# Language-model tower: attention, top-two routing and LSTM experts over steps

A Trainium2 kernel in raw Bass, and a series of changes to it. Each change is traced through the code, then its result is given.

The kernel runs STEPS steps. In each, a front of embedding, normalisation, attention and top-two routing feeds E = 8 LSTM experts of four gates, walked as NG * E = 32 units, and `run_front` interleaves the fronts of later steps with the experts of the current one. The tensor engine fills `gates`, the scalar engine applies tanh, and the vector engine forms C, H and the weighted `z32`, which the tensor engine projects and accumulates with the bias in the PSUM tensor `yp`. After a step's last expert the scalar engine copies `yp` to `yT_sb`, the tensor engine transposes it back into `yp`, the vector engine adds it into `h2`, and the sync engine stores `h2`. Hand-counted semaphores such as s_gate, s_tanh, s_h, s_z, s_y, s_yT, s_yback and s_yadd order all of this.

## The inputs

The reference program's inputs, by name, type and shape:

~~~text
x: int32 [16, 512]
L0_tok_emb_table: float32 [16, 89]
L0_tok_proj_w: float32 [528, 39]
L0_tok_proj_b: float32 [39]
L0_attn_W_qkv: float32 [128, 384]
L0_attn_b_qkv: float32 [384]
L0_attn_W_out: float32 [128, 128]
L0_attn_b_out: float32 [128]
L0_ffn_router_w: float32 [128, 8]
L0_ffn_router_b: float32 [8]
L0_ffn_Wi: float32 [8, 128, 512]
L0_ffn_Wh: float32 [8, 128, 512]
L0_ffn_b: float32 [8, 512]
L0_ffn_Wo: float32 [8, 128, 128]
L0_ffn_bo: float32 [8, 128]
~~~

## The kernel

This version passes the check below. Parts that the changes do not touch are left out, as marked.

~~~python
import concourse.bass as bass
from collections import namedtuple
from concourse import mybir
from contextlib import ExitStack
def lm_tower_kernel(nc, x_ids, frame_ids, emb_table, proj_w, proj_b, w_qkv, b_qkv, w_out, b_out,
                    router_w, router_b, wi, wh, b_lstm, wo, bo,
                    dft, vocab_col, vocab_rows, frame_rows, ident_dram, head_ones, band, parity, expert_m8, out):
    f32, f16, bf16, i32 = mybir.dt.float32, mybir.dt.float16, mybir.dt.bfloat16, mybir.dt.int32
    u16 = mybir.dt.uint16
    ALU = mybir.AluOpType
    ACT = mybir.ActivationFunctionType
    X = mybir.AxisListType.X
    P = 128
    STEPS, SEQ = x_ids.shape
    VOCAB, D_EMB = 16, 89
    D = w_out.shape[0]
    D_ENC = D - D_EMB
    NFFT, NFREQ = dft.shape[0], dft.shape[2]
    NFR = SEQ // NFFT + 1
    HEADS, DH = 8, 16
    NW = 64
    TF = SEQ - NW
    CH = TF // NW
    PAD = 8
    QB = 16
    KB = QB + 2 * PAD
    NBLK = TF // QB
    HB = NBLK // 2
    E = wi.shape[0]
    K = 2
    TILES = SEQ // P
    EPS = 1e-5
    W_SCALE, V_SCALE = 2.0 ** 6, 2.0 ** 8
    UNSCALE = 1.0 / (W_SCALE * V_SCALE)
    I, F, G, O = 0, 1, 2, 3
    ORDER = (I, G, F, O)
    HI, LO = 0, 1
    NG = 4
    Q_SCALE = 2.0 ** 4
    SP_AT = dict(ids=-16, qbd=-3, vz=1, rows=25, wrow=28)
    PE_AT = dict(emb=-10, xT=-6, qkv=-5, summary=-2, window=0, feature=6, values=12, proj=15, projT=16, x2T=19,
                 logits=21, maskT=25)
    ACT_AT = dict(h=-10, xT=-6, qkv=-5, split=-4, summary=0, window=3, pr_hi=7, feature=8, proj=15, x2T=19,
                  choice=21, maskT=25)
    DVE_AT = dict(onehot=-14, moments=-9, xn=-8, pw=-4, q_lo=-4, kv_lo=-3, v_win=-2, w_max=-1, s_max=1, s_sub=2, w_sum=3,
                  w_out=4, s_sum=5, s_norm=6, f_max=7, p_lo=8, p_T=9, f_sum=10, f_part=10, attn=13,
                  moments2=16, xn2=17, x_lo=20, choice1=21, choice2=21, weights=22)
    EARLY = 16
    LAG = 16
    MASKS_AT = 26
    YT_AT, YBACK_AT, YADD_AT = 5, 6, 7
    WT0 = 64
    XM_AT = 30
    ENC0 = 32
    ctx = ExitStack()
    with ctx:
        def sb(name, shape, dt=f32):
            return ctx.enter_context(nc.sbuf_tensor(name, shape, dt))
        def pb(name, shape, dt=f32):
            return ctx.enter_context(nc.psum_tensor(name, shape, dt))
        def sem(name):
            return ctx.enter_context(nc.semaphore(name))
# ... lines 63 to 66 left out
        C = sb("C", [P, E, K * SEQ])
        H = sb("H", [P, E, K * SEQ])
# ... lines 69 to 127 left out
        FB = pb("FB", [P, SEQ])
        FA = pb("FA", [P, 2, SEQ])
# ... lines 130 to 170 left out
        def gate_at(gate, e):
            return {I: e % 2, G: 2 + e % 2, F: 4, O: 5}[gate]
        TANH_C = gate_at(F, 0)
        NBJ = STEPS * NFR
# ... lines 175 to 177 left out
        VH, GP = VOCAB // 2, 64
# ... lines 179 to 189 left out
        SC = 384
        NSC = VH * NBJ // SC
        sq = [tmp[0:NP2, 0:2, b * SEQ:b * SEQ + SC] for b in range(2)]
        enc_dram = nc.dram_tensor("enc_scratch", (NBJ, D_ENC), f32, kind="Internal").ap()
        mask_dram = nc.dram_tensor("mask_scratch", (STEPS, K * E, SEQ), f16, kind="Internal").ap()
        mw_dram = nc.dram_tensor("mw_scratch", (STEPS, E, SEQ), f32, kind="Internal").ap()
# ... lines 196 to 249 left out
        S = {n: sem("f_" + n) for n in names.split()}
        def is_zero(b):
            return isinstance(b, int) and b == 0
        def is_one(b):
            return isinstance(b, int) and b == 1
        def run_front(front, t, s):
            if s == -1:
                front(t, 0)
                if t - LAG >= -EARLY:
                    front(t - LAG, 1)
                return
            if s == 0 and t < LAG:
                front(t + NG * E - LAG, 1)
            if 0 < s < STEPS - 1:
                front(t, s + 1)
            if s + 2 < STEPS and t >= NG * E - EARLY:
                front(t - NG * E, s + 2)
        def run_steps(step):
            for s in range(STEPS):
                step(s, s % 2, s == 0, s == STEPS - 1)
        def gates_to(s, e, g):
            if s == 0:
                return e * (NG - 1) + (g + 1 if g < 2 else NG - 1)
            return E * (NG - 1) + ((s - 1) * E + e) * NG + g + 1
        def width(s):
            return SEQ if s in (0, STEPS - 1) else K * SEQ
        def copies_to(s, e):
            n, full = (s - 1) * E + e + 1, (STEPS - 2) * E
            return 16 * (K * min(n, full) + max(0, n - full))
        def row(ap):
            return ap.rearrange("(a n) -> a n", a=1)
        def col(ap):
            return ap.rearrange("(n a) -> n a", a=1)
# ... lines 283 to 292 left out
        def _(sp):
            def load(dst, src, s):
                sp.dma_start(dst, src).then_inc(s, 16)
# ... lines 296 to 314 left out
            def front(t, b):
                B = places[min(b, 1)]
# ... lines 317 to 342 left out
                if t == SP_AT["wrow"]:
                    sp.wait_ge(S["wT"], b + 1)
                    if b:
                        sp.wait_ge(S["wout"], 16 * b)
                    load(mw_dram[b, :, :], B.wT, S["wout"])
            def sp_ids(b):
                B = places[min(b, 1)]
# ... lines 350 to 361 left out
            def mask_in(s, e):
                if e == 0:
                    sp.wait_ge(S["mout"], (s + 1) * 16)
                if e >= 2 or not is_zero(s):
                    sp.wait_ge(s_xm, s * E + e - 1)
                swapped = (s - 1) * E + e - 1
                if swapped > 0:
                    sp.wait_ge(s_h_swap, swapped)
                    sp.wait_ge(s_c_swap, swapped)
                sp.wait_ge(s_enc_out, 32)
                src = mask_dram[bass.ds(s, 1), :, :].rearrange("a (k e) t -> (a k) e t", k=K)[:, e, :]
                sp.dma_start(masks[:, e % 2, :, :], src.rearrange("(a k) t -> a k t", a=1)
                             .to_broadcast([P, K, SEQ])).then_inc(s_mask_in[e % 2], 16)
            def rows_in(s, e):
                if e == 0:
                    sp.wait_ge(S["wout"], (s + 1) * 16)
                n = s * E + e
                if n >= 2:
                    sp.wait_ge(s_z, n - 1)
                sp.dma_start(roww[:, e % 2, :], mw_dram[s, e:e + 1, :].to_broadcast([P, SEQ])) \
                    .then_inc(s_row_in[e % 2], 16)
            def copy_c(s, e):
                n = (s - 1) * E + e
                sp.wait_ge(s_c, n + 1)
                if n:
                    sp.wait_ge(s_c_swap, n)
                if s == 1:
                    sp.wait_ge(s_fill, 2 * E)
                    sp.wait_ge(S["ybo"], 1)
                    sp.wait_ge(S["wout"], 16)
                for k in range(width(s) // SEQ):
                    sp.dma_start(Cx[:, k * SEQ:(k + 1) * SEQ], C[:, e, (1 - k) * SEQ:(2 - k) * SEQ]).then_inc(s_c_copy, 16)
            def copy_h(s, e):
                n = (s - 1) * E + e
                sp.wait_ge(s_h, n + 1)
                if n:
                    sp.wait_ge(s_h_swap, n)
                if s == 1:
                    sp.wait_ge(s_fill, 2 * E)
                for k in range(width(s) // SEQ):
                    sp.dma_start(Hx[:, k * SEQ:(k + 1) * SEQ], H[:, e, (1 - k) * SEQ:(2 - k) * SEQ]).then_inc(s_h_copy, 16)
            def store(s, par):
                sp.wait_ge(s_yadd, s + 1)
                sp.wait_ge(s_enc_out, 32)
                sp.dma_start(out[bass.ds(s, 1), :, :].rearrange("a (t p) d -> p (a t) d", p=P),
                             h2[:, par, :, :]).then_inc(s_out, 16)
            def step(s, par, first, last):
                for t in range(NG * E):
                    e, g = t // NG, t % NG
                    if t == 9 and not first:
                        store(s - 1, 1 - par)
                    run_front(front, t, s)
                    if g == 0 and e < E - 1 and not first:
                        copy_c(s, e + 1)
                    elif g == 0 and e == E - 1 and not last:
                        copy_c(s + 1, 0)
                    if g == 1 and e < E - 2:
                        mask_in(s, e + 2)
                    if g == 2 and e < E - 2 and not first:
                        copy_h(s, e + 2)
                    elif g == 2 and e >= E - 2 and not last:
                        copy_h(s + 1, e + 2 - E)
                    if t in (MASKS_AT, MASKS_AT + 1) and not last:
                        mask_in(s + 1, t - MASKS_AT)
                    if g == 3 and e < E - 1:
                        rows_in(s, e + 1)
                    elif g == 3 and not last:
                        rows_in(s + 1, 0)
            for t in range(-EARLY, NG * E):
                run_front(front, t, -1)
                if t == PE_AT["values"] + 1:
                    sp.wait_ge(S["O"], 1)
                    load(wh_sb[:, :, :], wh.rearrange("e i n -> i e n"), s_wh_load)
                if t in (MASKS_AT, MASKS_AT + 1):
                    mask_in(0, t - MASKS_AT)
            rows_in(0, 0)
            run_steps(step)
            store(STEPS - 1, (STEPS - 1) % 2)
            sp.wait_ge(s_out, 16 * STEPS)
        @block.tensor
        def _(pe):
            mm = nc.tensor.matmul
            def keep_busy(n):
                for _ in range(n):
                    mm(yp[:, :], zeros[:, 0:P], zeros[:, 0:SEQ], start=True, stop=True)
            zeros = xnT[:, :].bitcast(f16)
            pe.wait_ge(s_warm, 1)
            keep_busy(9)
            pe.wait_ge(s_dft_lo, 1)
            for c in range(NSC):
                if c >= 2:
                    pe.wait_ge(s_sq, 2 * (c - 1))
                pe.wait_ge(s_oh64, 2 * (c + 1))
                for r in range(2):
# ... lines 456 to 474 left out
            def front(t, b):
                B = places[min(b, 1)]
# ... lines 477 to 494 left out
                if t == PE_AT["qkv"]:
                    pe.wait_ge(S["xnT"], b1)
                    if b >= 2:
                        pe.wait_ge(S["mrow"], b)
                        pe.wait_ge(S["wT"], b)
                    for j, dst, s in ((0, B.FA[:, 0, :], "qp"), (1, B.FA[:, 1, :], "kp"), (2, B.FB[:, :], "vp")):
                        mm(dst, wqkv_sb[:, j * D:(j + 1) * D], B.xnT[:, :], start=True, stop=True).then_inc(S[s], 1)
                if t == PE_AT["summary"]:
                    pe.wait_ge(S["pw"], b1)
                    pe.wait_ge(S["v"], b1)
                    mm(B.FB[:, :], hones[:, :], B.prod[:, :], start=True, stop=True).then_inc(S["sw"], 1)
                if t == PE_AT["window"]:
                    pe.wait_ge(S["qbd"], 64 * b1)
# ... lines 508 to 519 left out
                if t == PE_AT["feature"]:
                    pe.wait_ge(S["pf"], b1)
                    mm(B.FB[:, 0:TF], hones[:, :], B.prod[:, 0:TF], start=True, stop=True).then_inc(S["sf"], 1)
                if t == PE_AT["values"]:
                    pe.wait_ge(S["prT"], b1)
# ... lines 525 to 530 left out
                if t == PE_AT["proj"]:
                    pe.wait_ge(S["attn"], b1)
                    mm(B.FA[:, 1, :], wout_sb[:, :], B.attn[:, :], start=True, stop=True).then_inc(S["projT"], 1)
                if t == PE_AT["projT"]:
                    pe.wait_ge(S["projS"], b1)
# ... lines 536 to 555 left out
            def unit_gate(s, e, g, first):
# ... lines 557 to 559 left out
                if n > 2:
                    pe.wait_ge(s_tanh, n - 2)
                if g == 0:
                    pe.wait_ge(s_xm, s * E + e + 1)
                    if not first:
                        pe.wait_ge(s_h_swap, s * E + e - E + 1)
                rows_of = slice(gate * P, (gate + 1) * P)
                fed, other = gates[:, slot, 0:SEQ], gates[:, slot, SEQ:2 * SEQ]
                for wpart, vpart in ((HI, HI), (HI, LO), (LO, HI)):
                    last = mm(fed, wi_sb[:, e, wpart, rows_of], xm[:, e % 2, vpart, :],
                              start=(wpart == HI and vpart == HI), stop=(first and wpart == LO))
                if not first:
                    last = mm(fed, wh_sb[:, e, rows_of], H[:, e, 0:SEQ], start=False, stop=True)
                if width(s) > SEQ:
                    last = mm(other, wh_sb[:, e, rows_of], H[:, e, SEQ:2 * SEQ], start=True, stop=True)
                last.then_inc(s_gate, 1)
            def unit_y(s, e):
                pe.wait_ge(s_z, s * E + e + 1)
                mm(yp[:, :], wo_sb[:, e, :], z32[:, :], start=False, stop=(e == E - 1)).then_inc(s_y, 1)
            def y_bias(s):
                pe.wait_ge(S["wT"], s + 1)
                if s:
                    pe.wait_ge(s_yadd, s)
                mm(yp[:, :], bo_sb[WT0:WT0 + E, :], places[min(s, 1)].wT, start=True, stop=False).then_inc(S["ybo"], 1)
            def y_back(s):
                pe.wait_ge(s_yT, s + 1)
                for i in range(TILES):
                    last = nc.tensor.transpose(yp[:, i * P:(i + 1) * P], yT_sb[:, i * P:(i + 1) * P], ident[:, :])
                last.then_inc(s_yback, 1)
            def step(s, par, first, last):
                if s == 1:
                    pe.wait_ge(s_wh, 3)
                for t in range(NG * E):
                    e, g = t // NG, t % NG
                    if not first or ORDER[g] != F:
                        unit_gate(s, e, g, first)
                    if g == 1 and e == 2:
                        y_bias(s)
                        unit_y(s, 0)
                    if g == 0 and e > 2:
                        unit_y(s, e - 2)
                    elif g == 0 and e < 2 and not first:
                        unit_y(s - 1, e - 2 + E)
                    if t == YBACK_AT and not first:
                        y_back(s - 1)
                    run_front(front, t, s)
            pe.wait_ge(s_const, 16 * len(consts))
            pe.wait_ge(s_pad, 1)
            pe.wait_ge(s_prep, 3)
            def busy_ones(n):
                for _ in range(n):
                    mm(yp[:, :], identb[:, :], identb[:, :].rearrange("p (a k) -> p a k", a=1)
                       .to_broadcast([P, TILES, P]), start=True, stop=True)
            BUSY = {PE_AT["emb"]: 14, PE_AT["qkv"]: 3, PE_AT["summary"]: 18, PE_AT["window"]: 19,
                    PE_AT["feature"]: 12, PE_AT["values"]: 3, PE_AT["projT"]: 15, PE_AT["logits"]: 11,
                    PE_AT["maskT"]: 11, PE_AT["emb"] + NG * E: 13}
            busy_ones(5)
            for t in range(-EARLY, NG * E):
                run_front(front, t, -1)
                busy_ones(BUSY.get(t, 0))
            pe.wait_ge(s_wlo, 3)
            pe.wait_ge(s_wohalf, 1)
            run_steps(step)
            unit_y(STEPS - 1, E - 2)
            unit_y(STEPS - 1, E - 1)
            y_back(STEPS - 1)
        @block.scalar
        def _(act):
            A = nc.scalar.activation
            act.dma_start(dft_sb, dft.rearrange("n c f -> n (c f)")).then_inc(s_dft_in, 16)
            act.wait_ge(s_pad, 1)
            A(red[:, 0:1], kf[:, 0:1], ACT.Sqrt)
            act.wait_ge(s_dft_in, 16)
            act.wait_ge(s_dz, 1)
            A(dftz[:, HI, :, GP:NP2], dft_sb.rearrange("n (r f) -> n r f", r=2), ACT.Copy, scale=V_SCALE).then_inc(s_dft_hi, 1)
            for c in range(NSC):
                act.wait_ge(s_dft, 2 * c + 2)
                if c >= 2:
                    act.wait_ge(s_msq, c - 1)
                for r in range(2):
                    A(sq[c % 2][:, r, :], gates[0:NP2, c % 2, r * SEQ:r * SEQ + SC], ACT.Square,
# ... lines 641 to 643 left out
            def front(t, b):
                B = places[min(b, 1)]
                b1 = b + 1
                if t == ACT_AT["h"]:
                    act.wait_ge(S["emb"], b1)
                    if b >= 2:
                        act.wait_ge(S["h2"], b)
                    A(B.h_sb[:, :, :].rearrange("p t d -> p (t d)"), B.FA[:, 0, :], ACT.Copy).then_inc(S["hsb"], 1)
                if t == ACT_AT["xT"]:
                    act.wait_ge(S["xnTp"], b1)
                    A(B.xnT[:, :], B.FA[:, 0, :], ACT.Copy).then_inc(S["xnT"], 1)
                if t == ACT_AT["qkv"]:
                    act.wait_ge(s_prep, 3)
                    act.wait_ge(S["qp"], b1)
                    if b >= 2:
                        act.wait_ge(S["S"], b)
                    A(B.qT[:, :], B.FA[:, 0, :], ACT.Identity, bias=bqkv_sb[:, 0:1], scale=DH ** -0.5).then_inc(S["q"], 1)
                    act.wait_ge(S["q"], b1)
                    if b >= 2:
# ... lines 663 to 668 left out
                    A(B.kw[:, :], B.FA[:, 1, 0:NW], ACT.Identity, bias=bqkv_sb[:, 1:2])
                    A(B.kf[:, PAD:PAD + TF], B.FA[:, 1, NW:SEQ], ACT.Identity, bias=bqkv_sb[:, 1:2]).then_inc(S["k"], 1)
                    act.wait_ge(S["vp"], b1)
                    A(B.vw[:, :], B.FB[:, 0:NW], ACT.Identity, bias=bqkv_sb[:, 2:3])
# ... lines 673 to 692 left out
                if t == ACT_AT["proj"]:
                    act.wait_ge(S["projT"], b1)
                    A(B.xnT[:, :], B.FA[:, 1, :], ACT.Identity, bias=bout_sb[:, 0:1]).then_inc(S["projS"], 1)
                if t == ACT_AT["x2T"]:
                    act.wait_ge(S["x2p"], b1)
# ... lines 698 to 702 left out
                if t == ACT_AT["maskT"]:
# ... lines 704 to 707 left out
                    if b >= 2:
                        act.wait_ge(S["wout"], 16 * b)
                        act.wait_ge(S["ybo"], b)
                    A(B.wT, B.FB[WT0:WT0 + E, :], ACT.Copy).then_inc(S["wT"], 1)
            def gate_tanh(s, e, g, first):
                gate = ORDER[g]
                n = gates_to(s, e, g)
                act.wait_ge(s_gate, n)
                m = s * E + e
                if gate == F and m >= 1:
                    act.wait_ge(s_h, m)
                elif gate == O and m >= 1:
                    act.wait_ge(s_h, m)
                elif m >= 2:
                    act.wait_ge(s_c, m - 1)
                A(tmp[:, gate_at(gate, e), 0:width(s)], gates[:, (n - 1) % 2, 0:width(s)], ACT.Tanh, bias=bias_sb[:, e, gate:gate + 1],
                  scale=UNSCALE).then_inc(s_tanh, 1)
            def cell_tanh(s, e):
                act.wait_ge(s_c, s * E + e + 1)
                if s == 0 and e:
                    act.wait_ge(s_h, e)
                A(tmp[:, TANH_C, 0:width(s)], C[:, e, 0:width(s)], ACT.Tanh, scale=0.5).then_inc(s_tc, 1)
            def y_out(s):
                act.wait_ge(s_y, (s + 1) * E)
                A(yT_sb, yp[:, :], ACT.Copy).then_inc(s_yT, 1)
            def step(s, par, first, last):
                for t in range(NG * E):
                    e, g = t // NG, t % NG
                    if not first or ORDER[g] != F:
                        gate_tanh(s, e, g, first)
                    if t == YT_AT and not first:
                        y_out(s - 1)
                    if g == 3:
                        cell_tanh(s, e)
                    run_front(front, t, s)
            def split_wi_hi():
                act.wait_ge(s_wi_load, 16)
                v = wi_st.rearrange("p a (b n) -> p (a b) n", b=2)
                for c0, c1, half in ((0, 2, 0.5), (2, 3, 1.0), (3, 4, 0.5)):
                    A(wi_sb[:, :, HI, c0 * P:c1 * P], v[:, :, c0 * P:c1 * P], ACT.Copy,
                      scale=W_SCALE * half).then_inc(s_whi, 1)
            def fill_other(dst, i):
                for e in range(E):
                    A(dst[:, e, SEQ:2 * SEQ], state0[:, i, e:e + 1].to_broadcast([P, SEQ]), ACT.Copy).then_inc(s_fill, 1)
            def scale_wh():
                act.wait_ge(s_wh_load, 16)
                for c0, c1, half in ((0, 2, 0.5), (2, 3, 1.0), (3, 4, 0.5)):
                    A(wh_sb[:, :, c0 * P:c1 * P], wh_sb[:, :, c0 * P:c1 * P], ACT.Copy,
                      scale=W_SCALE * V_SCALE * 0.5 * half).then_inc(s_wh, 1)
            act.wait_ge(s_pw_in, 48)
            act.wait_ge(s_encT, 1)
            A(encT, FA[0:D_ENC, 0, 0:NBJ], ACT.Identity, bias=pbias).then_inc(s_encT_sb, 1)
            act.wait_ge(s_enc, 1)
            A(encA, FA[:, 1, 0:D_ENC], ACT.Copy).then_inc(s_enc_sb, 1)
            A(encB, FA[0:NBJ - P, 1, 64:64 + D_ENC], ACT.Copy).then_inc(s_enc_sb, 1)
            act.wait_ge(s_const, 16 * len(consts))
            for t in range(-EARLY, NG * E):
                run_front(front, t, -1)
                if t == ACT_AT["h"]:
                    split_wi_hi()
                    A(bias_t[:, :, :], bias_sb[:, :, :], ACT.Tanh).then_inc(s_state0, 1)
                if t == ACT_AT["summary"]:
                    act.wait_ge(s_state0, 2)
                    A(state0[:, 1, :], state0[:, 0, :], ACT.Tanh, scale=0.5).then_inc(s_state0, 1)
                if t == ACT_AT["maskT"]:
                    scale_wh()
                if t == ACT_AT["window"]:
                    act.wait_ge(s_wlo, 3)
                    fill_other(C, 0)
                if t == ACT_AT["feature"]:
                    act.wait_ge(s_state0, 4)
                    fill_other(H, 2)
            run_steps(step)
            y_out(STEPS - 1)
        @block.vector
        def _(dve):
            V = nc.vector
            TT, TS, STT = V.tensor_tensor, V.tensor_scalar, V.scalar_tensor_tensor
            V.memset(dftz_flat, 0.0).then_inc(s_dz, 1)
            V.memset(xnT[:, :], 0.0).then_inc(s_warm, 1)
            V.memset(pw_sb[32:GP, :], 0.0).then_inc(s_dz, 1)
            dve.wait_ge(s_stft_in, 32)
            for v0, v1 in ((0, 3), (3, 6), (6, 8)):
                for g in range(2):
                    a, n = g * VH + v0, v1 - v0
                    TT(onehot64[:, a * NBJ:(a + n) * NBJ].rearrange("p (v n) -> p v n", n=NBJ),
                       fid.rearrange("p (a n) -> p a n", a=1).to_broadcast([NFFT, n, NBJ]),
                       vrow[:, a:a + n].rearrange("p (v a) -> p v a", a=1).to_broadcast([NFFT, n, NBJ]),
                       ALU.is_equal).then_inc(s_oh64, 1)
                if v0 == 0:
                    dve.wait_ge(s_dft_hi, 1)
                    STT(out=dftz[:, LO, :, GP:NP2], in0=dft_sb.rearrange("n (r f) -> n r f", r=2), scalar=V_SCALE,
                        in1=dftz[:, HI, :, GP:NP2], op0=ALU.mult, op1=ALU.subtract).then_inc(s_dft_lo, 1)
            for c in range(NSC):
                dve.wait_ge(s_sq, 2 * c + 2)
                TT(mag[:, c * SC:(c + 1) * SC], sq[c % 2][:, 0, :], sq[c % 2][:, 1, :], ALU.add).then_inc(s_msq, 1)
            dve.wait_ge(s_const, 16 * len(consts))
            V.tensor_copy(identb[:, :], ident[:, :]).then_inc(s_prep, 1)
            V.tensor_copy(bandb[:, :], band_sb[:, :]).then_inc(s_prep, 1)
            TS(bqkv_sb[:, 0:1], bqkv_sb[:, 0:1], DH ** -0.5, None, ALU.mult)
# ... lines 808 to 810 left out
            def split_wi_lo():
                v = wi_st.rearrange("p a (b n) -> p (a b) n", b=2)
                for n, (c0, c1, half) in enumerate(((0, 2, 0.5), (2, 3, 1.0), (3, 4, 0.5))):
                    dve.wait_ge(s_whi, n + 1)
                    STT(out=wi_sb[:, :, LO, c0 * P:c1 * P], in0=v[:, :, c0 * P:c1 * P], scalar=W_SCALE * half,
                        in1=wi_sb[:, :, HI, c0 * P:c1 * P], op0=ALU.mult, op1=ALU.subtract).then_inc(s_wlo, 1)
            def wait(name, n):
                dve.wait_ge(S[name], n)
            def norm_stats(stats, src, names):
                for i in range(TILES):
                    last = V.bn_stats(stats[:, i, :], src(i))
                last.then_inc(S[names[0]], 1)
                return last
            def c3(ap, n):
                return ap.rearrange("p (n c) -> p n c", n=n)
            def bc(ap, n, c):
                return ap.rearrange("p (n a) -> p n a", a=1).to_broadcast([P, n, c])
            def front(t, b, q):
                B = places[min(b, 1)]
# ... lines 830 to 835 left out
                if t == DVE_AT["moments"]:
# ... lines 837 to 843 left out
                    wait("bnag", b1)
                    TS(B.veps[:, :], B.mv[:, :, 1], EPS, None, ALU.add).then_inc(S["veps"], 1)
                for at, ready, src, dst in (("xn", "rstd", lambda i: B.h_sb[:, i, :], "xn"),
                                            ("xn2", "rstd2", lambda i: h2[:, q, i, :], "xn2")):
# ... lines 848 to 978 left out
                M = lambda i: B.m4[:, i, :]
                Mb = lambda i: B.m4[:, i, :].rearrange("p (t a) -> p t a", a=1).to_broadcast([P, TILES, E])
                e8 = m8_sb[:, :].rearrange("p (a e) -> p a e", a=1).to_broadcast([P, TILES, E])
                if t == DVE_AT["choice1"]:
                    wait("lgp", b1)
                    TT(L, B.FA[:, 1, 0:TILES * E].rearrange("p (t e) -> p t e", e=E),
                       rb_sb[:, :].rearrange("p (a e) -> p a e", a=1).to_broadcast([P, TILES, E]), ALU.add).then_inc(S["lg"], 1)
                    wait("lg", b1)
                    V.tensor_reduce(M(0), L, axis=X, op=ALU.max).then_inc(S["m1"], 1)
# ... lines 988 to 993 left out
                if t == DVE_AT["choice2"]:
                    wait("im1", b1)
                    TT(K1, e8, Mb(1), ALU.is_equal).then_inc(S["k1"], 1)
                    wait("k1", b1)
                    STT(out=L2, in0=K1, scalar=-3.0e38, in1=L, op0=ALU.mult, op1=ALU.add).then_inc(S["l2"], 1)
                    wait("l2", b1)
                    V.tensor_reduce(M(2), L2, axis=X, op=ALU.max).then_inc(S["m2"], 1)
# ... lines 1001 to 1009 left out
                if t == DVE_AT["weights"]:
                    wait("ed", b1)
                    TS(M(7), M(6), 1.0, None, ALU.add).then_inc(S["sd"], 1)
                    wait("sd", b1)
                    V.reciprocal(M(8), M(7)).then_inc(S["w0"], 1)
# ... lines 1015 to 1019 left out
                    TT(IX2, K2, Mb(9), ALU.mult).then_inc(S["wb"], 1)
                    TT(B.mk_sel, K1, K2, ALU.add).then_inc(S["sel"], 1)
                    if b:
                        wait("sw_", b)
# ... lines 1024 to 1031 left out
            def masked_input(s, e, par, xfirst):
                dve.wait_ge(s_mask_in[e % 2], s * (16 * E // 2) + 16 * (e // 2 + 1))
                if e == 0:
                    dve.wait_ge(S["xlo"], s + 1)
                if not xfirst:
                    n = s * E + e - 2
                    dve.wait_ge(s_gate, gates_to(n // E, n % E, NG - 1))
                mv_ = masks[:, e % 2, 0:1, :].to_broadcast([P, 2, SEQ])
                TT(xm[:, e % 2, :, :], xs[:, par, :, :], mv_, ALU.mult).then_inc(s_xm, 1)
            halves = lambda ap: ap.rearrange("p (k t) -> p k t", t=SEQ)
            def swap_h(s, e):
                dve.wait_ge(s_h_copy, copies_to(s, e))
                w = width(s)
                V.copy_predicated(halves(H[:, e, 0:w]), masks[:, e % 2, 1:2, :].to_broadcast([P, w // SEQ, SEQ]).bitcast(u16),
                                  halves(Hx[:, 0:w])).then_inc(s_h_swap, 1)
            def swap_c(s, e):
                dve.wait_ge(s_c_copy, copies_to(s, e))
                w = width(s)
                V.copy_predicated(halves(C[:, e, 0:w]), masks[:, e % 2, 1:2, :].to_broadcast([P, w // SEQ, SEQ]).bitcast(u16),
                                  halves(Cx[:, 0:w])).then_inc(s_c_swap, 1)
            def hidden(s, e):
                dve.wait_ge(s_tc, s * E + e + 1)
                dve.wait_ge(s_tanh, gates_to(s, e, 3))
                w = width(s)
                STT(out=H[:, e, 0:w], in0=tmp[:, gate_at(O, e), 0:w], scalar=1.0, in1=tmp[:, TANH_C, 0:w],
                    op0=ALU.add, op1=ALU.mult).then_inc(s_h, 1)
            def input_part(s, e, first):
                dve.wait_ge(s_tanh, gates_to(s, e, 1))
                at_i, at_g = tmp[:, gate_at(I, e), 0:width(s)], tmp[:, gate_at(G, e), 0:width(s)]
                if first:
                    STT(out=C[:, e, 0:SEQ], in0=at_i, scalar=1.0, in1=at_g,
                        op0=ALU.add, op1=ALU.mult).then_inc(s_c, 1)
                    return
                STT(out=at_i, in0=at_i, scalar=1.0, in1=at_g,
                    op0=ALU.add, op1=ALU.mult).then_inc(s_u, 1)
            def cell(s, e):
                dve.wait_ge(s_tanh, gates_to(s, e, 2))
                dve.wait_ge(s_c_swap, s * E + e - E + 1)
                w = width(s)
                at_f = tmp[:, gate_at(F, e), 0:w]
                STT(out=at_f, in0=at_f, scalar=1.0, in1=C[:, e, 0:w],
                    op0=ALU.add, op1=ALU.mult).then_inc(s_v, 1)
                dve.wait_ge(s_v, s * E + e - E + 1)
                dve.wait_ge(s_u, s * E + e - E + 1)
                STT(out=C[:, e, 0:w], in0=at_f, scalar=0.5, in1=tmp[:, gate_at(I, e), 0:w],
                    op0=ALU.mult, op1=ALU.add).then_inc(s_c, 1)
            def chosen(s, e):
                n = s * E + e
                dve.wait_ge(s_row_in[e % 2], 16 * (s * (E // 2) + e // 2 + 1))
                dve.wait_ge(s_h, n + 1)
                if n:
                    dve.wait_ge(s_y, n)
                TT(z32[:, :], H[:, e, 0:SEQ], roww[:, e % 2, :], ALU.mult).then_inc(s_z, 1)
            def add_y(s, par):
                dve.wait_ge(s_yback, s + 1)
                dve.wait_ge(S["h2"], s + 1)
                flat = h2[:, par, :, :].rearrange("p t d -> p (t d)")
                TT(flat, flat, yp[:, :], ALU.add).then_inc(s_yadd, 1)
            def step(s, par, first, last):
                for t in range(NG * E):
                    e, g = t // NG, t % NG
                    if g == 0 and e:
                        hidden(s, e - 1)
                    elif g == 0 and not first:
                        hidden(s - 1, E - 1)
                    if g == 1 and e < E - 1:
                        masked_input(s, e + 1, par, first and e == 0)
                    if g == 1 and e < E - 1 and not first:
                        swap_h(s, e + 1)
                    if t == XM_AT and not last:
                        masked_input(s + 1, 0, 1 - par, False)
                        swap_h(s + 1, 0)
                    if t == YADD_AT and not first:
                        add_y(s - 1, 1 - par)
                    if g == 3 and e < E - 1 and not first:
                        swap_c(s, e + 1)
                    elif g == 3 and e == E - 1 and not last:
                        swap_c(s + 1, 0)
                    if g == 2 and e:
                        chosen(s, e - 1)
                    elif g == 2 and not first:
                        chosen(s - 1, E - 1)
                    run_front(lambda u, b: front(u, b, b % 2), t, s)
                    if g == 1:
                        input_part(s, e, first)
                    if g == 2 and not first:
                        cell(s, e)
            dve.wait_ge(s_pad, 1)
            V.memset(lab[:, :, :], 0.0)
            for t in range(-EARLY, NG * E):
                run_front(lambda u, b: front(u, b, b % 2), t, -1)
                if t == DVE_AT["xn"]:
                    split_wi_lo()
                    dve.wait_ge(s_state0, 1)
                    STT(out=state0[:, 0, :], in0=bias_t[:, :, I], scalar=1.0, in1=bias_t[:, :, G],
                        op0=ALU.add, op1=ALU.mult).then_inc(s_state0, 1)
                if t == DVE_AT["w_out"]:
                    dve.wait_ge(s_state0, 3)
                    STT(out=state0[:, 2, :], in0=bias_t[:, :, O], scalar=1.0, in1=state0[:, 1, :],
                        op0=ALU.add, op1=ALU.mult).then_inc(s_state0, 1)
                if t == DVE_AT["moments2"]:
                    dve.wait_ge(s_wo_load, 48)
                    TS(wo_sb[:, :, :], wo_sb[:, :, :], 0.5, None, ALU.mult).then_inc(s_wohalf, 1)
            masked_input(0, 0, 0, True)
            run_steps(step)
            hidden(STEPS - 1, E - 1)
            chosen(STEPS - 1, E - 1)
            add_y(STEPS - 1, (STEPS - 1) % 2)
        @block.gpsimd
        def _(pool):
            G_ = nc.gpsimd
            for side in (kf0, vf0):
                G_.memset(side[:, 0:PAD], 0.0)
                G_.memset(side[:, PAD + TF:], 0.0)
            G_.memset(kf[:, 0:PAD], 0.0)
            G_.memset(kf[:, PAD + TF:], 0.0)
            G_.memset(vf[:, 0:PAD], 0.0)
            G_.memset(vf[:, PAD + TF:], 0.0)
            G_.memset(mhalf[:, :], -0.5).then_inc(s_pad, 1)
            pool.wait_ge(s_msq, NSC)
            G_.memset(diag0_flat, 0.0).then_inc(s_zero, 1)
            pool.wait_ge(s_dft, 2 * NSC)
            pool.wait_ge(s_enc, 1)
            pool.wait_ge(S["onehot"], 1)
            G_.memset(diag_flat, 0.0).then_inc(s_zero, 1)
            def front(t, b):
                B = places[min(b, 1)]
                b1 = b + 1
                for at, ve, rs in (("moments", "veps", "rstd"), ("moments2", "veps2", "rstd2")):
                    if t == DVE_AT[at]:
                        pool.wait_ge(S[ve], b1)
                        G_.tensor_tensor(B.rstd[:, :], B.veps[:, :], mhalf[:, :], ALU.pow).then_inc(S[rs], 1)
            def step(s, par, first, last):
                for t in range(NG * E):
                    run_front(front, t, s)
            pool.wait_ge(s_zero, 2)
            for t in range(-EARLY, NG * E):
                run_front(front, t, -1)
            run_steps(step)
def kernel(**inputs):
# ... lines 1172 to 1176 left out
    STEPS, SEQ = ids.shape
    NFFT, VOCAB, ENC0, D_EMB, D = 64, 16, 32, 89, 128
    NFR, NFREQ, P, DH, PAD, QB, E = SEQ // NFFT + 1, NFFT // 2 + 1, 128, 16, 8, 16, 8
# ... lines 1180 to 1194 left out
    data = {
# ... lines 1196 to 1204 left out
        "vocab_rows": np.tile(np.arange(VOCAB, dtype=np.float32), (NFFT, 1)),
# ... lines 1206 to 1210 left out
        "expert_m8": np.tile(np.arange(E, dtype=np.float32) - E, (P, 1)),
# ... lines 1212 to 1214 left out
    for name, a in data.items():
        a = np.ascontiguousarray(a)
        arrays["in_" + name] = a
        args.append(nc.dram_tensor("in_" + name, a.shape, mb.dt.from_np(a.dtype), kind="ExternalInput").ap())
    args.append(nc.dram_tensor("out_dram", (STEPS, SEQ, D), mb.dt.float32, kind="ExternalOutput").ap())
# ... lines 1220 to 1223 left out
~~~

## The check

Each version is built for the chip and then run in the instruction-level simulator with its race detector on. The run must end, and the outputs must be finite and agree with the reference within bounds. A version can fail by a data race (a PSUM bank conflict among them), a semaphore race, a deadlock, NaN or inf, wrong values, a read of memory that it has not written, or a refusal by the build. The simulator fills memory that was never written with NaN and refuses most reads of bytes that still belong to an earlier tile.

## Change 1, to the kernel above

This one passes the check and is taken as given; a later change starts from it.

~~~diff
--- before.py
+++ after.py
@@ -1082,6 +1082,24 @@
                 if n:
                     dve.wait_ge(s_y, n)
                 TT(z32[:, :], H[:, e, 0:SEQ], roww[:, e % 2, :], ALU.mult).then_inc(s_z, 1)
+            def chosen_last():
+                s, e = STEPS - 1, E - 1
+                half = [slice(r * SEQ // 2, (r + 1) * SEQ // 2) for r in range(2)]
+                dve.wait_ge(s_row_in[e % 2], 16 * (s * (E // 2) + e // 2 + 1))
+                dve.wait_ge(s_tanh, gates_to(s, e, 3))
+                for r in range(2):
+                    STT(out=H[:, e, half[r]], in0=tmp[:, gate_at(O, e), half[r]], scalar=1.0, in1=roww[:, e % 2, half[r]],
+                        op0=ALU.add, op1=ALU.mult).then_inc(s_h, 1)
+                    if r == 0:
+                        dve.wait_ge(s_tc, STEPS * E)
+                    dve.wait_ge(s_h, STEPS * E + r)
+                    TT(H[:, e, half[r]], H[:, e, half[r]], tmp[:, TANH_C, half[r]], ALU.mult).then_inc(s_z, 1)
+            def add_rows():
+                s, n = STEPS - 1, TILES // 2
+                for r in range(2):
+                    dve.wait_ge(s_yback, s + 1 + r)
+                    flat = h2[:, s % 2, r * n:(r + 1) * n, :].rearrange("p t d -> p (t d)")
+                    TT(flat, flat, FA[:, r, 0:n * P], ALU.add).then_inc(s_yadd, 1)
             def add_y(s, par):
                 dve.wait_ge(s_yback, s + 1)
                 dve.wait_ge(S["h2"], s + 1)
~~~

## Change 2, on top of change 1

~~~diff
--- before.py
+++ after.py
@@ -405,6 +405,12 @@
                 sp.wait_ge(s_enc_out, 32)
                 sp.dma_start(out[bass.ds(s, 1), :, :].rearrange("a (t p) d -> p (a t) d", p=P),
                              h2[:, par, :, :]).then_inc(s_out, 16)
+            def store_halves():
+                s, n = STEPS - 1, TILES // 2
+                for r in range(2):
+                    sp.wait_ge(s_yadd, s + 1 + r)
+                    sp.dma_start(out[s, r * n * P:(r + 1) * n * P, :].rearrange("(t p) d -> p t d", p=P),
+                                 h2[:, s % 2, r * n:(r + 1) * n, :]).then_inc(s_out, 16)
             def step(s, par, first, last):
                 for t in range(NG * E):
                     e, g = t // NG, t % NG
@@ -436,8 +442,8 @@
                     mask_in(0, t - MASKS_AT)
             rows_in(0, 0)
             run_steps(step)
-            store(STEPS - 1, (STEPS - 1) % 2)
-            sp.wait_ge(s_out, 16 * STEPS)
+            store_halves()
+            sp.wait_ge(s_out, 16 * (STEPS + 1))
         @block.tensor
         def _(pe):
             mm = nc.tensor.matmul
@@ -575,12 +581,26 @@
                 last.then_inc(s_gate, 1)
             def unit_y(s, e):
                 pe.wait_ge(s_z, s * E + e + 1)
-                mm(yp[:, :], wo_sb[:, e, :], z32[:, :], start=False, stop=(e == E - 1)).then_inc(s_y, 1)
+                mm(yp[:, :], wo_sb[:, e, :], z32[:, :], start=False, stop=(e == (E - 3 if s == STEPS - 1 else E - 1))).then_inc(s_y, 1)
             def y_bias(s):
                 pe.wait_ge(S["wT"], s + 1)
                 if s:
                     pe.wait_ge(s_yadd, s)
                 mm(yp[:, :], bo_sb[WT0:WT0 + E, :], places[min(s, 1)].wT, start=True, stop=False).then_inc(S["ybo"], 1)
+            y_at = lambda i: FA[:, 2 * i // TILES, i % (TILES // 2) * P:(i % (TILES // 2) + 1) * P]
+            def y_rows_zero():
+                nil = identb[WT0:WT0 + 1, 0:P // 2].rearrange("p (a k) -> p a k", a=1).to_broadcast([1, TILES, P // 2])
+                for r in range(2):
+                    mm(FA[:, r, 0:SEQ // 2], identb[WT0:WT0 + 1, :], nil, start=True, stop=False, skip_group_check=True)
+            def y_rows(e, i, w, stop):
+                return mm(y_at(i), w[:, i * P:(i + 1) * P], wo_sb[:, e, :],
+                          start=False, stop=stop, skip_group_check=True)
+            def y_rows_last():
+                for r in range(2):
+                    pe.wait_ge(s_z, STEPS * E + r)
+                    for i in range(r * TILES // 2, (r + 1) * TILES // 2):
+                        last = y_rows(E - 1, i, H[:, E - 1, 0:SEQ], i % (TILES // 2) == TILES // 2 - 1)
+                    last.then_inc(s_yback, 1)
             def y_back(s):
                 pe.wait_ge(s_yT, s + 1)
                 for i in range(TILES):
@@ -620,9 +640,15 @@
             pe.wait_ge(s_wlo, 3)
             pe.wait_ge(s_wohalf, 1)
             run_steps(step)
-            unit_y(STEPS - 1, E - 2)
-            unit_y(STEPS - 1, E - 1)
-            y_back(STEPS - 1)
+            y_rows_zero()
+            pe.wait_ge(s_z, STEPS * E - 1)
+            for i in range(TILES):
+                y_rows(E - 2, i, z32, False)
+            pe.wait_ge(s_yT, STEPS)
+            for i in range(TILES):
+                mm(y_at(i), yT_sb[:, i * P:(i + 1) * P], ident[:, :],
+                   start=False, stop=False, skip_group_check=True)
+            y_rows_last()
         @block.scalar
         def _(act):
             A = nc.scalar.activation
@@ -728,7 +754,7 @@
                     act.wait_ge(s_h, e)
                 A(tmp[:, TANH_C, 0:width(s)], C[:, e, 0:width(s)], ACT.Tanh, scale=0.5).then_inc(s_tc, 1)
             def y_out(s):
-                act.wait_ge(s_y, (s + 1) * E)
+                act.wait_ge(s_y, (s + 1) * E if s < STEPS - 1 else (s + 1) * E - 2)
                 A(yT_sb, yp[:, :], ACT.Copy).then_inc(s_yT, 1)
             def step(s, par, first, last):
                 for t in range(NG * E):
@@ -737,6 +763,8 @@
                         gate_tanh(s, e, g, first)
                     if t == YT_AT and not first:
                         y_out(s - 1)
+                    if last and e == E - 1 and g == 0:
+                        y_out(s)
                     if g == 3:
                         cell_tanh(s, e)
                     run_front(front, t, s)
@@ -778,7 +806,6 @@
                     act.wait_ge(s_state0, 4)
                     fill_other(H, 2)
             run_steps(step)
-            y_out(STEPS - 1)
         @block.vector
         def _(dve):
             V = nc.vector
@@ -1152,9 +1179,8 @@
                     TS(wo_sb[:, :, :], wo_sb[:, :, :], 0.5, None, ALU.mult).then_inc(s_wohalf, 1)
             masked_input(0, 0, 0, True)
             run_steps(step)
-            hidden(STEPS - 1, E - 1)
-            chosen(STEPS - 1, E - 1)
-            add_y(STEPS - 1, (STEPS - 1) % 2)
+            chosen_last()
+            add_rows()
         @block.gpsimd
         def _(pool):
             G_ = nc.gpsimd
~~~

The change finishes the last step in halves, accumulating row-major output in FA, copying yp out early, and adding and storing each half separately. Two things are to be checked: whether all earlier readers of FA are ordered before y_rows_zero overwrites it, and whether the s_y, s_z, s_h and s_yback counts awaited for the last step match the increments made before each wait.

For s = STEPS - 1, `0 < s < STEPS - 1` and `s + 2 < STEPS` are both false, so `run_front` calls no front and every front read of FA is issued before the last step. Before `y_rows_zero()` the tensor engine has run `unit_y(s, 5)`, which waits for s_z at 8 * STEPS - 2. The vector engine adds that count in the last step's `chosen(s, 5)`, after `hidden(s, 5)` has waited for s_tc and s_tanh counts that the scalar engine adds in the same step. The Trainium skill's PSUM page gives both queues strict FIFO order, so all those reads precede the zeroing.

The `unit_y(s, ...)` calls of s = STEPS - 1 add 6 to s_y, reaching 8 * STEPS - 2, which `y_out(s)` and `chosen(s, 6)` await. `chosen` leaves s_z at 8 * STEPS - 1, awaited before `y_rows(E - 2, i, z32, False)`. `hidden` leaves s_h at 8 * STEPS - 1, and `chosen_last` adds one before each wait for `STEPS * E + r`. Its products bring s_z to the counts `y_rows_last` awaits. `y_back` gives STEPS - 1 of s_yback and `y_rows_last` two more, matching `s + 1 + r` in `add_rows`.

Verdict: it passes the check.

Result: the version passed the check.

## Change 3, on top of change 2

~~~diff
--- before.py
+++ after.py
@@ -581,9 +581,21 @@
                 last.then_inc(s_gate, 1)
             def unit_y(s, e):
                 pe.wait_ge(s_z, s * E + e + 1)
-                mm(yp[:, :], wo_sb[:, e, :], z32[:, :], start=False, stop=(e == (E - 3 if s == STEPS - 1 else E - 1))).then_inc(s_y, 1)
+                if s == STEPS - 1:
+                    for i in range(TILES):
+                        last = y_rows(e, i, z32, False)
+                    last.then_inc(s_y, 1)
+                    return
+                mm(yp[:, :], wo_sb[:, e, :], z32[:, :], start=False, stop=(e == E - 1)).then_inc(s_y, 1)
             def y_bias(s):
                 pe.wait_ge(S["wT"], s + 1)
+                if s == STEPS - 1:
+                    y_rows_zero()
+                    for i in range(TILES):
+                        last = mm(y_at(i), places[1].wT[:, i * P:(i + 1) * P], bo_sb[WT0:WT0 + E, :],
+                                  start=False, stop=False, skip_group_check=True)
+                    last.then_inc(S["ybo"], 1)
+                    return
                 if s:
                     pe.wait_ge(s_yadd, s)
                 mm(yp[:, :], bo_sb[WT0:WT0 + E, :], places[min(s, 1)].wT, start=True, stop=False).then_inc(S["ybo"], 1)
@@ -640,14 +652,7 @@
             pe.wait_ge(s_wlo, 3)
             pe.wait_ge(s_wohalf, 1)
             run_steps(step)
-            y_rows_zero()
-            pe.wait_ge(s_z, STEPS * E - 1)
-            for i in range(TILES):
-                y_rows(E - 2, i, z32, False)
-            pe.wait_ge(s_yT, STEPS)
-            for i in range(TILES):
-                mm(y_at(i), yT_sb[:, i * P:(i + 1) * P], ident[:, :],
-                   start=False, stop=False, skip_group_check=True)
+            unit_y(STEPS - 1, E - 2)
             y_rows_last()
         @block.scalar
         def _(act):
@@ -754,7 +759,7 @@
                     act.wait_ge(s_h, e)
                 A(tmp[:, TANH_C, 0:width(s)], C[:, e, 0:width(s)], ACT.Tanh, scale=0.5).then_inc(s_tc, 1)
             def y_out(s):
-                act.wait_ge(s_y, (s + 1) * E if s < STEPS - 1 else (s + 1) * E - 2)
+                act.wait_ge(s_y, (s + 1) * E)
                 A(yT_sb, yp[:, :], ACT.Copy).then_inc(s_yT, 1)
             def step(s, par, first, last):
                 for t in range(NG * E):
@@ -763,8 +768,6 @@
                         gate_tanh(s, e, g, first)
                     if t == YT_AT and not first:
                         y_out(s - 1)
-                    if last and e == E - 1 and g == 0:
-                        y_out(s)
                     if g == 3:
                         cell_tanh(s, e)
                     run_front(front, t, s)
~~~

The change accumulates the last step's bias and all its expert outputs directly in FA, calling y_rows_zero from y_bias, and drops the last step's y_out. Two things are to be checked: whether every earlier reader of FA has finished when y_bias calls y_rows_zero in the last step, and whether s_y and S["ybo"] still reach each awaited count, protecting z32 and wT.

`y_bias(s)` runs at e = 2, g = 1, and `run_front` calls no front when s = STEPS - 1, so the last front reads of FA are issued in step STEPS - 2. On the scalar side `pe.wait_ge(S["wT"], s + 1)` needs the wT copy at t = 25, the largest entry of ACT_AT, behind that engine's FA reads. On the vector side `unit_gate` at e = 2, g = 0 has waited for s_xm at s * E + 3, added by the last step's `masked_input(s, 2)`, behind the front's final vector work at t = 22. Both queues are strict FIFO, so the readers are done before `y_rows_zero()`.

s_y stands at 8 * (STEPS - 1) after `unit_y(STEPS - 2, 7)`, the most any remaining `y_out` awaits. Seven last-step `unit_y` calls add one each, on the last of TILES in-order matmuls, while `chosen` awaits at most 8 * STEPS - 2 before it overwrites z32; `chosen_last` writes H instead. S["ybo"] ends at STEPS, while the scalar engine awaits at most STEPS - 1, and no front rewrites wT after the bias matmuls read it.

Verdict: it passes the check.

Result: the version passed the check.

## Change 4, on top of change 2

~~~diff
--- before.py
+++ after.py
@@ -589,9 +589,9 @@
                 mm(yp[:, :], bo_sb[WT0:WT0 + E, :], places[min(s, 1)].wT, start=True, stop=False).then_inc(S["ybo"], 1)
             y_at = lambda i: FA[:, 2 * i // TILES, i % (TILES // 2) * P:(i % (TILES // 2) + 1) * P]
             def y_rows_zero():
-                nil = identb[WT0:WT0 + 1, 0:P // 2].rearrange("p (a k) -> p a k", a=1).to_broadcast([1, TILES, P // 2])
+                nil = identb[0:1, P // 2:P].rearrange("p (a k) -> p a k", a=1).to_broadcast([1, TILES, P // 2])
                 for r in range(2):
-                    mm(FA[:, r, 0:SEQ // 2], identb[WT0:WT0 + 1, :], nil, start=True, stop=False, skip_group_check=True)
+                    mm(FA[:, r, 0:SEQ // 2], identb[0:1, :], nil, start=True, stop=False, skip_group_check=True)
             def y_rows(e, i, w, stop):
                 return mm(y_at(i), w[:, i * P:(i + 1) * P], wo_sb[:, e, :],
                           start=False, stop=stop, skip_group_check=True)
~~~

The change takes both operands of the matmuls in y_rows_zero from row 0 of identb, with columns P // 2 to P as the moving one. Two things are to be checked: whether identb[0:1, P // 2:P] holds only zeros, and whether the one-row matmuls at partition 0 still clear and write every partition and column of FA on which y_rows accumulates.

`V.tensor_copy(identb[:, :], ident[:, :])` fills identb from the identity that `y_back` transposes with, and the tensor engine passes `pe.wait_ge(s_prep, 3)` before its steps. Row 0 of an identity holds its single one in column 0. The slice `identb[0:1, P // 2:P]` covers columns 64 to 127, so all 64 elements are zero, and `nil` repeats them TILES times.

The stationary operand `identb[0:1, :]` has 128 columns, so each matmul writes 128 output partitions. Both operands sit on partition 0, so the contraction is over that one row, and every product has a zero factor. The moving operand has TILES * 64 columns, which equals SEQ // 2, the width of `FA[:, r, 0:SEQ // 2]`. By the Trainium skill's PSUM page a matmul that starts a group clears the written bits of the whole 2 KiB bank on every quadrant it writes, here all four, then overwrites its own columns. `y_at(i)` places TILES // 2 tiles of 128 columns in each plane, again SEQ // 2 columns. Every element that `y_rows` accumulates on therefore starts as a written zero.

Verdict: it passes the check.

Result: the version passed the check.
